# A change to a kernel

A Trainium2 kernel in Tile for eight cores. Each change is traced through the code before it is run; then its result is given, and at the end why.

## The inputs

From the reference program:

~~~python
kernel_name = 'mk_decoder_postln_d1_seqx_r8_aa621c'
~~~

The reference program's inputs, by name, type and shape, before any split over the cores:

~~~text
x: bfloat16 [64, 64, 256]
ctx_1024: bfloat16 [64, 64, 128]
fside_BxSx2_0: bfloat16 [64, 64, 2]
L0_attn_Wq: bfloat16 [256, 256]
L0_attn_bq: bfloat16 [256]
L0_attn_Wk: bfloat16 [256, 256]
L0_attn_bk: bfloat16 [256]
L0_attn_Wv: bfloat16 [256, 256]
L0_attn_bv: bfloat16 [256]
L0_attn_Wo: bfloat16 [256, 256]
L0_attn_bo: bfloat16 [256]
L0_xattn_Wq: bfloat16 [256, 256]
L0_xattn_Wkv: bfloat16 [128, 512]
L0_xattn_Wout: bfloat16 [256, 256]
L0_xattn_bout: bfloat16 [256]
L0_ffn_w_gate: bfloat16 [1024, 256]
L0_ffn_w_up: bfloat16 [1024, 256]
L0_ffn_w_down: bfloat16 [256, 1024]
~~~

## The kernel

This version passes the check below. Parts that the changes do not touch are left out, as marked.

~~~python
import math
import ml_dtypes
import numpy as np
from concourse import mybir
from concourse.kernels.custom_comms.operand import get_peer_info
from concourse.libnrt import PhysicalAddress, logical_to_physical_core_id
BF = mybir.dt.bfloat16
F32 = mybir.dt.float32
ACT = mybir.ActivationFunctionType
ALU = mybir.AluOpType
SH = ("core_a", "core_b", "hbm")
def input_shard_spec():
# ... lines 13 to 17 left out
def _const_tables():
    p = np.arange(128)
    ident = np.eye(128, dtype=np.float32)
    start = 2 ** (-(2 ** (-(math.log2(16) - 3))))
# ... lines 22 to 24 left out
    bias = np.zeros((128, 8, 64), np.float32)
    for pair in range(8):
        for par in range(2):
            rows = slice(64 * par, 64 * par + 64)
            kk = k[rows][:, None]
            bias[rows, pair, :] = np.where(kk <= q[None, :], -4 * slopes[2 * pair + par] * (q[None, :] - kk), -1e5)
    mask = np.zeros((128, 8), np.float32)
    for par in range(2):
        mask[:, par] = (p // 16) % 2 == par
    for c in range(4):
        mask[:, 2 + c] = (p // 8) % 4 == c
    ones_s = np.zeros((128, 32), np.float32)
    ones_s[:64, :16] = 1
    ones_s[64:, 16:] = 1
    ones_x = np.zeros((128, 2, 32), np.float32)
    for ab in range(2):
        ones_x[:64, ab, 16 * ab : 16 * ab + 8] = 1
        ones_x[64:, ab, 16 * ab + 8 : 16 * ab + 16] = 1
    avg = np.full((128, 128), 1.0 / 256, np.float32)
    cm = np.zeros((128, 2, 256), np.float32)
    for ft in range(2):
        cm[:, ft, :] = -1.0 / 256
        cm[p, ft, ft * 128 + p] += 1.0
    sel = np.zeros((128, 2, 128), np.float32)
    for a in range(2):
        for h in range(2):
            for t in range(2):
                cols = np.arange(128) % 8 == a * 4 + h * 2 + t
                sel[a * 2 + h, 0, cols] = 1.0
                sel[4 + a * 2 + h, 1, cols] = -1.0 if t == 0 else 1.0
    one = np.concatenate([ident, mask, bias.reshape(128, 512)], axis=1).astype(ml_dtypes.bfloat16)
    two = np.concatenate(
        [ones_s, ones_x.reshape(128, 64), avg, cm.reshape(128, 512), sel.reshape(128, 256)], axis=1
    ).astype(ml_dtypes.bfloat16)
    small = np.zeros((128, 8), np.float32)
    small[:, 0:6] = mask[:, 0:6]
    small[:, 6] = 1e-5
    return one, two, small
def kernel(tc, ins, outs):
# ... lines 64 to 72 left out
    halves = range(2)
    with tc.sbuf_pool(name="sb", bufs=1) as sb, tc.sbuf_pool(name="wk", bufs=2) as wk, tc.psum_pool(
        name="ps", bufs=1
    ) as ps:
        def unit(name):
            return ps.tile([128, 2, 512], F32, name=name, tag="u", bufs=4)
        xT = sb.tile([128, 2, 512], BF, name="xT")
        wqT = sb.tile([128, 2, 256], BF, name="wqT")
        wkT = sb.tile([128, 2, 256], BF, name="wkT")
        wvT = sb.tile([128, 2, 256], BF, name="wvT")
        cT = sb.tile([128, 1, 512], BF, name="cT")
        wxoT = sb.tile([128, 2, 256], BF, name="wxoT")
        wgT = sb.tile([128, 2, 1024], BF, name="wgT")
        wuT = sb.tile([128, 2, 1024], BF, name="wuT")
        wdT = sb.tile([128, 8, 256], BF, name="wdT")
        one = sb.tile([128, 648], BF, name="one")
        two = sb.tile([128, 992], BF, name="two")
        small = sb.tile([128, 8], F32, name="small")
        pos = sb.tile([128, 4, 2], BF, name="pos")
        wo = sb.tile([128, 2, 256], BF, name="wo")
        wxq = sb.tile([128, 2, 256], BF, name="wxq")
        wkv = sb.tile([128, 1, 512], BF, name="wkv")
        bcol = sb.tile([128, 4, 2], BF, name="bcol")
        nc.scalar.dma_start(out=pos[:], in_=f2d.rearrange("(i p) a -> p i a", p=128))
        nc.scalar.dma_start(out=small[:], in_=small_d[:, :])
        nc.scalar.dma_start(out=bcol[:, 0, :], in_=ins["L0_attn_bq"].rearrange("(t p) -> p t", p=128))
        nc.scalar.dma_start(out=one[:], in_=one_d[:, :])
        nc.sync.dma_start_transpose(xT[:], x2d)
        nc.sync.dma_start_transpose(wqT[:], ins["L0_attn_Wq"][:, :])
        nc.sync.dma_start_transpose(wkT[:], ins["L0_attn_Wk"][:, :])
        nc.sync.dma_start_transpose(wvT[:], ins["L0_attn_Wv"][:, :])
        nc.sync.dma_start(out=two[:], in_=two_d[:, :])
        nc.sync.dma_start(out=wkv[:, 0, :], in_=ins["L0_xattn_Wkv"][:, :])
        nc.sync.dma_start_transpose(cT[:], c2d)
        nc.sync.dma_start(out=wo[:], in_=ins["L0_attn_Wo"].rearrange("(t p) o -> p t o", p=128))
        nc.sync.dma_start(out=wxq[:], in_=ins["L0_xattn_Wq"].rearrange("(t p) o -> p t o", p=128))
        nc.sync.dma_start_transpose(wxoT[:], ins["L0_xattn_Wout"][:, :])
        nc.sync.dma_start_transpose(wgT[:], ins["L0_ffn_w_gate"][:, :])
        nc.sync.dma_start_transpose(wuT[:], ins["L0_ffn_w_up"][:, :])
        nc.sync.dma_start_transpose(wdT[:], ins["L0_ffn_w_down"][:, :])
        for i, nm in enumerate(["L0_attn_bv", "L0_attn_bo", "L0_xattn_bout"]):
            nc.gpsimd.dma_start(out=bcol[:, 1 + i, :], in_=ins[nm].rearrange("(t p) -> p t", p=128))
        ident = one[:, 0:128]
        bmask = one[:, 128:136]
        abias = one[:, 136:648].rearrange("p (t r q) -> p t r q", t=2, r=4)
        ones_s = two[:, 0:32]
        ones_x = two[:, 32:96].rearrange("p (a c) -> p a c", a=2)
        avg = two[:, 96:224]
        cm = two[:, 224:736].rearrange("p (t o) -> p t o", t=2)
        sel = two[:, 736:992].rearrange("p (c o) -> p c o", c=2)
        eps = small[:, 6:7]
        warm = sb.tile([128, 512], BF, name="warm")
        nc.vector.memset(warm[:], 0.0)
        vbd = [sb.tile([128, 4, 8, 32], BF, name=f"vbd{h}") for h in halves]
        vx = [sb.tile([128, 4, 768], BF, name=f"vx{h}") for h in halves]
        brow = sb.tile([128, 2, 256], BF, name="brow")
        onesr = sb.tile([128, 256], BF, name="onesr")
        mhalf = sb.tile([128, 2], F32, name="mhalf")
        nc.vector.memset(vbd[0][:], 0.0)
        nc.vector.memset(vbd[1][:], 0.0)
        nc.vector.memset(brow[:], 0.0)
        nc.gpsimd.memset(onesr[:], 1.0)
        nc.gpsimd.memset(mhalf[:], -0.5)
        for h in halves:
            nc.gpsimd.memset(vx[h][:], 0.0)
        pw = unit("pw")
        for i in range(11):
            nc.tensor.matmul(pw[:, i % 2, :], warm[:, 0:128], warm[:], start=True, stop=True)
        ang = sb.tile([128, 4, 2, 4], F32, name="ang")
        an1 = sb.tile([128, 32], F32, name="an1")
        trg = sb.tile([128, 4, 8], BF, name="trg")
        a3 = ang[:, :, 1, :].rearrange("p i (a h) -> p i a h", a=2)
        nc.vector.tensor_copy(a3[:, :, :, 0], pos[:])
        nc.vector.tensor_scalar(a3[:, :, :, 1], pos[:], 0.01, None, op0=ALU.mult)
        nc.vector.tensor_scalar(ang[:, :, 0, :], ang[:, :, 1, :], math.pi / 2, None, op0=ALU.add)
        angf = ang[:].rearrange("p i c a -> p (i c a)")
        MAGIC = 12582912.0
        nc.vector.tensor_scalar(an1[:], angf, 1.0 / (2 * math.pi), MAGIC, op0=ALU.mult, op1=ALU.add)
        nc.vector.tensor_scalar(an1[:], an1[:], MAGIC, -2 * math.pi, op0=ALU.subtract, op1=ALU.mult)
        nc.vector.tensor_tensor(angf, angf, an1[:], op=ALU.add)
        nc.vector.tensor_scalar(angf, angf, math.pi, -math.pi, op0=ALU.min, op1=ALU.max)
        nc.scalar.activation(trg[:].rearrange("p i c -> p (i c)"), angf, ACT.Sin)
        tc.keep_in_program_order(nc.scalar.preload_act_table_set("natural_log_exp_and_others"))
        qT = [sb.tile([128, 2, 256], BF, name=f"qT{h}") for h in halves]
        kbd = [sb.tile([128, 2, 4, 2, 64], BF, name=f"kbd{h}") for h in halves]
        kxbd = [sb.tile([128, 2, 4, 4, 64], BF, name=f"kxbd{h}") for h in halves]
        qr = [sb.tile([128, 2, 256], BF, name=f"qr{h}") for h in halves]
        x1T = [sb.tile([128, 2, 256], BF, name=f"x1T{h}") for h in halves]
        x2T = [sb.tile([128, 2, 256], BF, name=f"x2T{h}") for h in halves]
        cs = sb.tile([128, 2, 512], BF, name="cs")
# ... lines 163 to 252 stand in the diff
            a = w2.rearrange("p t (f c) -> p t f c", c=2)
            b = w.rearrange("p t (f c) -> p t f c", c=2)
            nc.gpsimd.tensor_copy(a[:, :, :, 0], b[:, :, :, 1])
# ... lines 256 to 541 stand in the diff
            for h in range(2):
                tl = slice(2 * h, 2 * h + 2)
                for arm in tc.SwitchCoreId([mybir.EngineType.Pool, mybir.EngineType.SP], n=256):
                    rank = arm.logical % 8
                    base = arm.logical - rank
                    root = PhysicalAddress.from_phys(logical_to_physical_core_id(base, arm.node_id_4), node_id=arm.node_id_4)
                    if rank:
                        pa = PhysicalAddress.from_phys(int(arm) % 128, node_id=arm.node_id_4)
                        peer = get_peer_info(pa, root)
                        cc.remote_dma(
                            every[:, rank, tl, :],
                            mine[:, tl, :],
                            remote_sem=cc.sems[h],
                            pid=peer.peer_pid,
                            routing_id=peer.peer_routing_id,
                            dma_engine_mask=peer.peer_dma_mask,
                        )
                    else:
                        if h == 0:
                            cc.wait_entry_barrier(synchronizes=[every[:]])
                        total = 0
                        for r in range(1, 8):
                            pa = PhysicalAddress.from_phys(
                                logical_to_physical_core_id(base + r, arm.node_id_4), node_id=arm.node_id_4
                            )
                            total += bin(get_peer_info(pa, root).peer_dma_mask).count("1")
                        cc.wait_inc(cc.sems[h], total, acquire=[every[:, 1:8, tl, :]])
                        nc.sync.dma_start(out=out_v[:, 0, tl, :], in_=mine[:, tl, :])
                        for i in (2 * h, 2 * h + 1):
                            nc.sync.dma_start(out=out_v[:, 1:8, i, :], in_=every[:, 1:8, i, :])
~~~

## The check

Each version is built for the chip and then run in the instruction-level simulator with its race detector on. The run must end, and the outputs must be finite and agree with the reference within bounds. A version can fail by a data race, a semaphore race, a deadlock, NaN or inf, wrong values, a read of memory that it has not written, or a refusal by the build. The simulator fills memory that was never written with NaN and refuses most reads of bytes that still belong to an earlier tile. Tile gives a tile its slot at its first write; tiles of one tag take their slots in the order in which the code first writes them, while other ready work may be reordered; a deadlock over slots is found when the kernel is built.

## Change 1, to the kernel above

~~~diff
--- before.py
+++ after.py
@@ -163,90 +163,8 @@
         woc = sb.tile([128, 2, 256], BF, name="woc")
         wxoc = sb.tile([128, 2, 256], BF, name="wxoc")
         mine = sb.tile([128, 4, 256], BF, name="mine")
-        def proj_qk(h):
-            pq = unit("pq")
-            pk = unit("pk")
-            for w, pp in ((wqT, pq), (wkT, pk)):
-                for ft in range(2):
-                    for kt in range(2):
-                        nc.tensor.matmul(
-                            pp[:, ft, 0:256],
-                            w[:, kt, 128 * ft : 128 * ft + 128],
-                            xT[:, kt, 256 * h : 256 * h + 256],
-                            start=kt == 0,
-                            stop=kt == 1,
-                        )
-            for ft in range(2):
-                nc.vector.tensor_scalar(qT[h][:, ft, :], pq[:, ft, 0:256], bcol[:, 0, ft : ft + 1], None, op0=ALU.add)
-            kc = wk.tile([128, 2, 256], BF, name="kc")
-            nc.scalar.activation(kc[:], pk[:, :, 0:256], ACT.Copy)
-            for par in range(2):
-                nc.vector.tensor_scalar(
-                    kbd[h][:, :, :, par, :],
-                    kc[:].rearrange("p t (b s) -> p t b s", b=4),
-                    small[:, par : par + 1],
-                    None,
-                    op0=ALU.mult,
-                )
-        def proj_v(h):
-            pv = unit("pv")
-            for b in range(4):
-                t0 = 256 * h + 64 * b
-                for kt in range(2):
-                    for par in range(2):
-                        nc.tensor.matmul(
-                            pv[64 * par : 64 * par + 64, 0, 128 * b : 128 * b + 128],
-                            xT[:, kt, t0 : t0 + 64],
-                            wvT[:, kt, :].rearrange("p (r z c) -> p r z c", z=2, c=16)[:, :, par, :],
-                            start=kt == 0,
-                            stop=kt == 1,
-                        )
-            for par in range(2):
-                nc.vector.tensor_copy(
-                    vbd[h][64 * par : 64 * par + 64, :, :, 16 * par : 16 * par + 16],
-                    pv[64 * par : 64 * par + 64, 0, :].rearrange("p (b r c) -> p b r c", b=4, c=16),
-                )
-        def prep_wo():
-            pw = unit("pwo")
-            for it in range(2):
-                for ot in range(2):
-                    nc.tensor.matmul(
-                        pw[:, 0, 256 * it : 256 * it + 256],
-                        wo[:, ot, 128 * it : 128 * it + 128],
-                        cm[:, ot, :],
-                        start=ot == 0,
-                        stop=ot == 1,
-                    )
-            nc.vector.tensor_copy(woc[:].rearrange("p t o -> p (t o)"), pw[:, 0, :])
-            for kt in range(2):
-                nc.tensor.matmul(pw[0:1, 1, 0:256], bcol[:, 1, kt : kt + 1], woc[:, kt, :], start=kt == 0, stop=False)
-            for kt in range(2):
-                nc.tensor.matmul(pw[0:1, 1, 0:256], bcol[:, 2, kt : kt + 1], cm[:, kt, :], start=False, stop=kt == 1)
-            for kt in range(2):
-                nc.tensor.matmul(pw[0:1, 1, 256:512], bcol[:, 3, kt : kt + 1], cm[:, kt, :], start=kt == 0, stop=kt == 1)
-            nc.vector.tensor_copy(brow[0:1, :, :].rearrange("p t o -> p (t o)"), pw[0:1, 1, :])
-        def prep_wxo():
-            pw = unit("pwx")
-            for it in range(2):
-                for ot in range(2):
-                    nc.tensor.matmul(
-                        pw[:, 0, 256 * it : 256 * it + 256],
-                        wxoT[:, ot, 128 * it : 128 * it + 128],
-                        cm[:, ot, :],
-                        start=ot == 0,
-                        stop=ot == 1,
-                    )
-            nc.vector.tensor_copy(wxoc[:].rearrange("p t o -> p (t o)"), pw[:, 0, :])
-        def prep_cs():
-            trT = sb.tile([8, 512], BF, name="trT")
-            pt = unit("ptr")
-            for i in range(4):
-                nc.tensor.matmul(pt[0:8, 0, 128 * i : 128 * i + 128], trg[:, i, :], ident, start=True, stop=True)
-            nc.vector.tensor_copy(trT[:], pt[0:8, 0, :])
-            pc = unit("pc")
-            for c in range(2):
-                nc.tensor.matmul(pc[:, c, :], sel[0:8, c, :], trT[:], start=True, stop=True)
-            nc.scalar.activation(cs[:], pc[:], ACT.Copy)
+        gt = [sb.tile([128, 8, 256], BF, name=f"gt{h}") for h in halves]
+        trT = sb.tile([8, 512], BF, name="trT")
         wk2 = sb.tile([128, 1, 256], BF, name="wk2")
         wxq2 = sb.tile([128, 2, 256], BF, name="wxq2")
         def swap_pairs(w2, w):
@@ -256,286 +174,400 @@
             nc.gpsimd.tensor_copy(a[:, :, :, 1], b[:, :, :, 0])
         swap_pairs(wk2[:], wkv[:, :, 0:256])
         swap_pairs(wxq2[:], wxq[:])
-        def rope(dst, pq, h, eng):
-            t1 = wk.tile([128, 2, 256], BF, name="t1")
-            t2 = wk.tile([128, 2, 256], BF, name="t2")
-            for t, c in ((t1, 0), (t2, 1)):
-                nc.vector.tensor_tensor(
-                    t[:],
-                    pq[:, c, :].rearrange("p (t s) -> p t s", t=2),
-                    cs[:, c, 256 * h : 256 * h + 256].unsqueeze(1).broadcast_to([128, 2, 256]),
-                    op=ALU.mult,
-                )
-            eng.tensor_tensor(dst[:], t1[:], t2[:], op=ALU.add)
-        def cross_k(h):
-            pp = unit("pkx")
-            for c, w in ((0, wkv), (1, wk2)):
+        ops = {}
+        R = {}
+        def op(eng, name, *deps):
+            def add(fn):
+                ops[name] = (eng, deps, fn)
+                return fn
+            return add
+        def mm(out, lhsT, rhs, first, last):
+            nc.tensor.matmul(out, lhsT, rhs, start=first, stop=last, skip_group_check=True)
+        def two_col(ap):
+            return ap.rearrange("p (t s) -> p t s", t=2)
+        @op("P", "tr")
+        def _():
+            pt = R["tr"] = unit("ptr")
+            for i in range(4):
+                mm(pt[0:8, 0, 128 * i : 128 * i + 128], trg[:, i, :], ident, True, True)
+        @op("A", "trT", "tr")
+        def _():
+            nc.scalar.activation(trT[:], R["tr"][0:8, 0, :], ACT.Copy)
+        @op("P", "pc", "trT")
+        def _():
+            pc = R["pc"] = unit("pc")
+            for c in range(2):
+                mm(pc[:, c, :], sel[0:8, c, :], trT[:], True, True)
+        @op("A", "cs", "pc")
+        def _():
+            nc.scalar.activation(cs[:], R["pc"][:], ACT.Copy)
+        def centred(name, w, wc):
+            @op("P", name)
+            def _():
+                pw = R[name] = unit("pw" + name)
+                for it in range(2):
+                    for ot in range(2):
+                        mm(pw[:, 0, 256 * it : 256 * it + 256], w[:, ot, 128 * it : 128 * it + 128], cm[:, ot, :], ot == 0, ot == 1)
+            @op("V", name + "c", name)
+            def _():
+                nc.vector.tensor_copy(wc[:].rearrange("p t o -> p (t o)"), R[name][:, 0, :])
+        centred("wo", wo, woc)
+        centred("wx", wxoT, wxoc)
+        @op("P", "br", "woc")
+        def _():
+            pb = R["br"] = unit("pbr")
+            for kt in range(2):
+                mm(pb[0:1, 0, 0:256], bcol[:, 1, kt : kt + 1], woc[:, kt, :], kt == 0, False)
+            for kt in range(2):
+                mm(pb[0:1, 0, 0:256], bcol[:, 2, kt : kt + 1], cm[:, kt, :], False, kt == 1)
+            for kt in range(2):
+                mm(pb[0:1, 0, 256:512], bcol[:, 3, kt : kt + 1], cm[:, kt, :], kt == 0, kt == 1)
+        @op("V", "brc", "br")
+        def _():
+            nc.vector.tensor_copy(brow[0:1, :, :].rearrange("p t o -> p (t o)"), R["br"][0:1, 0, :])
+        def half_ops(h):
+            H = "AB"[h]
+            tok = slice(256 * h, 256 * h + 256)
+            def hop(eng, name, *deps):
+                return op(eng, H + name, *[d[1:] if d[0] == "*" else H + d for d in deps])
+            r = {}
+            for nm, w in (("q", wqT), ("k", wkT)):
+                @hop("P", nm)
+                def _(nm=nm, w=w):
+                    pp = r[nm] = unit("p" + nm)
+                    for ft in range(2):
+                        for kt in range(2):
+                            mm(pp[:, ft, 0:256], w[:, kt, 128 * ft : 128 * ft + 128], xT[:, kt, tok], kt == 0, kt == 1)
+            @hop("V", "qe", "q")
+            def _():
                 for ft in range(2):
-                    nc.tensor.matmul(
-                        pp[:, c, 256 * ft : 256 * ft + 256],
-                        w[:, 0, 128 * ft : 128 * ft + 128],
-                        cT[:, 0, 256 * h : 256 * h + 256],
-                        start=True,
-                        stop=True,
-                    )
-            kr = wk.tile([128, 2, 256], BF, name="kr")
-            rope(kr, pp, h, nc.gpsimd)
-            for c in range(4):
-                nc.gpsimd.tensor_scalar(
-                    kxbd[h][:, :, :, c, :],
-                    kr[:].rearrange("p t (b s) -> p t b s", b=4),
-                    small[:, 2 + c : 3 + c],
-                    None,
-                    op0=ALU.mult,
-                )
-        def cross_v(h):
-            pv = unit("pvx")
-            for b in range(4):
-                t0 = 256 * h + 64 * b
+                    nc.vector.tensor_scalar(qT[h][:, ft, :], r["q"][:, ft, 0:256], bcol[:, 0, ft : ft + 1], None, op0=ALU.add)
+            @hop("A", "kc", "k")
+            def _():
+                kc = r["kc"] = wk.tile([128, 2, 256], BF, name="kc")
+                nc.scalar.activation(kc[:], r["k"][:, :, 0:256], ACT.Copy)
+            @hop("V", "kb", "kc")
+            def _():
                 for par in range(2):
-                    nc.tensor.matmul(
-                        pv[64 * par : 64 * par + 64, 0, 128 * b : 128 * b + 128],
-                        cT[:, 0, t0 : t0 + 64],
-                        wkv[:, 0, 256:512].rearrange("p (r z c) -> p r z c", z=2, c=8)[:, :, par, :],
-                        start=True,
-                        stop=True,
-                    )
-            for par in range(2):
-                nc.vector.tensor_copy(
-                    vx[h][64 * par : 64 * par + 64, :, :].rearrange("p b (q c) -> p b q c", c=48)[:, :, :, 8 * par : 8 * par + 8],
-                    pv[64 * par : 64 * par + 64, 0, :].rearrange("p (b q c) -> p b q c", b=4, c=8),
-                )
-        def normalize(pol):
-            ln = wk.tile([128, 512], F32, name="ln")
-            nc.scalar.activation(ln[:], pol[:, 1, :], ACT.Ln)
-            r = wk.tile([128, 512], F32, name="r")
-            nc.scalar.activation(r[:], ln[:], ACT.Exp, scale=-1.0)
-            at = wk.tile([128, 2, 256], BF, name="at")
-            nc.vector.tensor_tensor(at[:].rearrange("p t s -> p (t s)"), pol[:, 0, :], r[:], op=ALU.mult)
-            return at
-        def lnorm(pz, dst):
-            sq = wk.tile([128, 512], BF, name="sq")
-            nc.scalar.activation(sq[:], pz[:, 0, :], ACT.Square)
-            yield
-            for ft in range(2):
-                nc.tensor.matmul(pz[:, 1, 0:256], avg, sq[:, 256 * ft : 256 * ft + 256], start=ft == 0, stop=ft == 1)
-            lv = wk.tile([128, 256], F32, name="lv")
-            nc.scalar.activation(lv[:], pz[:, 1, 0:256], ACT.Ln, bias=eps)
-            rs = wk.tile([128, 256], F32, name="rs")
-            nc.scalar.activation(rs[:], lv[:], ACT.Exp, scale=-0.5)
-            nc.vector.tensor_tensor(
-                dst[:],
-                pz[:, 0, :].rearrange("p (t s) -> p t s", t=2),
-                rs[:].unsqueeze(1).broadcast_to([128, 2, 256]),
-                op=ALU.mult,
-            )
-            yield
-        def self_scores(h, pts):
+                    nc.vector.tensor_scalar(
+                        kbd[h][:, :, :, par, :],
+                        r["kc"][:].rearrange("p t (b s) -> p t b s", b=4),
+                        small[:, par : par + 1],
+                        None,
+                        op0=ALU.mult,
+                    )
+            @hop("P", "v")
+            def _():
+                pv = r["v"] = unit("pv")
+                for b in range(4):
+                    t0 = 256 * h + 64 * b
+                    for kt in range(2):
+                        for par in range(2):
+                            mm(
+                                pv[64 * par : 64 * par + 64, 0, 128 * b : 128 * b + 128],
+                                xT[:, kt, t0 : t0 + 64],
+                                wvT[:, kt, :].rearrange("p (r z c) -> p r z c", z=2, c=16)[:, :, par, :],
+                                kt == 0,
+                                kt == 1,
+                            )
+            @hop("V", "ve", "v")
+            def _():
+                for par in range(2):
+                    nc.vector.tensor_copy(
+                        vbd[h][64 * par : 64 * par + 64, :, :, 16 * par : 16 * par + 16],
+                        r["v"][64 * par : 64 * par + 64, 0, :].rearrange("p (b r c) -> p b r c", b=4, c=16),
+                    )
             for rp in range(2):
-                s = unit("s")
-                for r in range(2):
-                    rg = 2 * rp + r
-                    nc.tensor.matmul(
-                        s[:, r, :].rearrange("p (t b q) -> p t b q", t=2, b=4),
-                        ident,
-                        abias[:, :, rg, :].unsqueeze(2).broadcast_to([128, 2, 4, 64]),
-                        start=True,
-                        stop=False,
-                        skip_group_check=True,
-                    )
+                @hop("P", f"s{rp}", "qe", "kb")
+                def _(rp=rp):
+                    s = r["s", rp] = unit("s")
+                    for g in range(2):
+                        mm(
+                            s[:, g, :].rearrange("p (t b q) -> p t b q", t=2, b=4),
+                            ident,
+                            abias[:, :, 2 * rp + g, :].unsqueeze(2).broadcast_to([128, 2, 4, 64]),
+                            True,
+                            False,
+                        )
+                    for ft in range(2):
+                        for b in range(4):
+                            for g in range(2):
+                                rows = slice(32 * (2 * rp + g), 32 * (2 * rp + g) + 32)
+                                mm(
+                                    s[:, g, 256 * ft + 64 * b : 256 * ft + 64 * b + 64],
+                                    kbd[h][rows, ft, b, :, :],
+                                    qT[h][rows, ft, 64 * b : 64 * b + 64],
+                                    False,
+                                    True,
+                                )
+                @hop("A", f"e{rp}", f"s{rp}")
+                def _(rp=rp):
+                    pt = r["pt", rp] = wk.tile([128, 2, 512], BF, name="pt", bufs=8)
+                    nc.scalar.activation(pt[:], r["s", rp][:], ACT.Exp, scale=0.25)
+            @hop("P", "o", "ve", "e0", "e1")
+            def _():
+                pol = r["pol"] = unit("pol")
+                for rg in range(4):
+                    mm(pol[32 * rg : 32 * rg + 32, 1, :], ones_s, r["pt", rg // 2][:, rg % 2, :], True, True)
                 for ft in range(2):
                     for b in range(4):
-                        for r in range(2):
-                            rg = 2 * rp + r
-                            rows = slice(32 * rg, 32 * rg + 32)
-                            nc.tensor.matmul(
-                                s[:, r, 256 * ft + 64 * b : 256 * ft + 64 * b + 64],
-                                kbd[h][rows, ft, b, :, :],
-                                qT[h][rows, ft, 64 * b : 64 * b + 64],
-                                start=False,
-                                stop=True,
-                                skip_group_check=True,
+                        for rg in range(4):
+                            mm(
+                                pol[32 * rg : 32 * rg + 32, 0, 256 * ft + 64 * b : 256 * ft + 64 * b + 64],
+                                vbd[h][:, b, 4 * ft + rg, :],
+                                r["pt", rg // 2][:, rg % 2, 256 * ft + 64 * b : 256 * ft + 64 * b + 64],
+                                True,
+                                True,
                             )
-                pt = wk.tile([128, 2, 512], BF, name="pt", bufs=8)
-                nc.scalar.activation(pt[:], s[:], ACT.Exp, scale=0.25)
-                pts.append(pt)
-                yield
-        def self_out(h, pts):
-            pol = unit("pol")
             for ft in range(2):
+                @hop("P", f"O{ft}", "ve", f"x{2 * ft}e", f"x{2 * ft + 1}e", "vxe")
+                def _(ft=ft):
+                    if ft == 0:
+                        r["POL"] = unit("pol")
+                    pol = r["POL"]
+                    for z in range(2):
+                        for rg in range(4):
+                            mm(
+                                pol[32 * rg : 32 * rg + 32, 1, 256 * ft : 256 * ft + 256],
+                                ones_x[:, z, :],
+                                r["PT", ft, rg // 2][:, rg % 2, 256 * z : 256 * z + 256],
+                                z == 0,
+                                z == 1,
+                            )
+                    for b in range(4):
+                        for z in range(2):
+                            for rg in range(4):
+                                w0 = (4 * ft + rg) * 96 + 32 * z
+                                mm(
+                                    pol[32 * rg : 32 * rg + 32, 0, 256 * ft + 64 * b : 256 * ft + 64 * b + 64],
+                                    vx[h][:, b, w0 : w0 + 32],
+                                    r["PT", ft, rg // 2][:, rg % 2, 256 * z + 64 * b : 256 * z + 64 * b + 64],
+                                    z == 0,
+                                    z == 1,
+                                )
+            for up in range(2):
+                c = (lambda t: t.upper()) if up else (lambda t: t)
+                pk = "POL" if up else "pol"
+                dst = (x2T if up else x1T)[h]
+                @hop("A", c("ln"), "O1" if up else "o")
+                def _(pk=pk, up=up):
+                    ln = r["ln", up] = wk.tile([128, 512], F32, name="ln")
+                    nc.scalar.activation(ln[:], r[pk][:, 1, :], ACT.Ln)
+                @hop("A", c("r"), c("ln"))
+                def _(up=up):
+                    rr = r["r", up] = wk.tile([128, 512], F32, name="r")
+                    nc.scalar.activation(rr[:], r["ln", up][:], ACT.Exp, scale=-1.0)
+                @hop("V", c("at"), c("r"))
+                def _(up=up, pk=pk):
+                    at = r["at", up] = wk.tile([128, 2, 256], BF, name="at")
+                    nc.vector.tensor_tensor(
+                        at[:].rearrange("p t s -> p (t s)"), r[pk][:, 0, :], r["r", up][:], op=ALU.mult
+                    )
+                @hop("P", c("wp"), "*brc", *(["n1"] if up else []))
+                def _(up=up):
+                    pz = r["pz", up] = unit("pz")
+                    for o in range(2):
+                        z = pz[:, 0, 256 * o : 256 * o + 256]
+                        mm(z, brow[:, up, 128 * o : 128 * o + 128], onesr[:], o == 0, False)
+                        if up:
+                            mm(z, ident, x1T[h][:, o, :], False, False)
+                        else:
+                            for kt in range(2):
+                                mm(z, cm[:, kt, 128 * o : 128 * o + 128], xT[:, kt, tok], False, False)
+                @hop("P", c("w"), c("wp"), c("at"), "*wxc" if up else "*woc")
+                def _(up=up):
+                    for o in range(2):
+                        z = r["pz", up][:, 0, 256 * o : 256 * o + 256]
+                        for kt in range(2):
+                            mm(z, (wxoc if up else woc)[:, kt, 128 * o : 128 * o + 128], r["at", up][:, kt, :], False, kt == 1)
+                @hop("A", c("sq"), c("w"))
+                def _(up=up):
+                    sq = r["sq", up] = wk.tile([128, 512], BF, name="sq")
+                    nc.scalar.activation(sq[:], r["pz", up][:, 0, :], ACT.Square)
+                @hop("P", c("av"), c("sq"))
+                def _(up=up):
+                    for ft in range(2):
+                        mm(r["pz", up][:, 1, 0:256], avg, r["sq", up][:, 256 * ft : 256 * ft + 256], ft == 0, ft == 1)
+                @hop("A", c("lv"), c("av"))
+                def _(up=up):
+                    lv = wk.tile([128, 256], F32, name="lv")
+                    nc.scalar.activation(lv[:], r["pz", up][:, 1, 0:256], ACT.Ln, bias=eps)
+                    rs = r["rs", up] = wk.tile([128, 256], F32, name="rs")
+                    nc.scalar.activation(rs[:], lv[:], ACT.Exp, scale=-0.5)
+                @hop("V", "n2" if up else "n1", c("lv"))
+                def _(up=up, dst=dst):
+                    nc.vector.tensor_tensor(
+                        dst[:],
+                        two_col(r["pz", up][:, 0, :]),
+                        r["rs", up][:].unsqueeze(1).broadcast_to([128, 2, 256]),
+                        op=ALU.mult,
+                    )
+            @hop("P", "Q", "n1")
+            def _():
+                pq = r["Q"] = unit("pqx")
+                for c, w in ((0, wxq), (1, wxq2)):
+                    for o in range(2):
+                        for kt in range(2):
+                            mm(pq[:, c, 256 * o : 256 * o + 256], w[:, kt, 128 * o : 128 * o + 128], x1T[h][:, kt, :], kt == 0, kt == 1)
+            @hop("P", "K")
+            def _():
+                pp = r["K"] = unit("pkx")
+                for c, w in ((0, wkv), (1, wk2)):
+                    for ft in range(2):
+                        mm(pp[:, c, 256 * ft : 256 * ft + 256], w[:, 0, 128 * ft : 128 * ft + 128], cT[:, 0, tok], True, True)
+            def rope(dst, pq):
+                t1 = wk.tile([128, 2, 256], BF, name="t1")
+                t2 = wk.tile([128, 2, 256], BF, name="t2")
+                for t, c in ((t1, 0), (t2, 1)):
+                    nc.vector.tensor_tensor(
+                        t[:], two_col(pq[:, c, :]), cs[:, c, tok].unsqueeze(1).broadcast_to([128, 2, 256]), op=ALU.mult
+                    )
+                nc.vector.tensor_tensor(dst[:], t1[:], t2[:], op=ALU.add)
+            @hop("V", "Qr", "Q", "*cs")
+            def _():
+                rope(qr[h], r["Q"])
+            @hop("V", "Kr", "K", "*cs")
+            def _():
+                kr = r["kr"] = wk.tile([128, 2, 256], BF, name="kr")
+                rope(kr, r["K"])
+            @hop("V", "Kb", "Kr")
+            def _():
+                for c in range(4):
+                    nc.vector.tensor_scalar(
+                        kxbd[h][:, :, :, c, :],
+                        r["kr"][:].rearrange("p t (b s) -> p t b s", b=4),
+                        small[:, 2 + c : 3 + c],
+                        None,
+                        op0=ALU.mult,
+                    )
+            @hop("P", "vx")
+            def _():
+                pv = r["vx"] = unit("pvx")
                 for b in range(4):
-                    for rg in range(4):
-                        nc.tensor.matmul(
-                            pol[32 * rg : 32 * rg + 32, 0, 256 * ft + 64 * b : 256 * ft + 64 * b + 64],
-                            vbd[h][:, b, 4 * ft + rg, :],
-                            pts[rg // 2][:, rg % 2, 256 * ft + 64 * b : 256 * ft + 64 * b + 64],
-                            start=True,
-                            stop=True,
+                    t0 = 256 * h + 64 * b
+                    for par in range(2):
+                        mm(
+                            pv[64 * par : 64 * par + 64, 0, 128 * b : 128 * b + 128],
+                            cT[:, 0, t0 : t0 + 64],
+                            wkv[:, 0, 256:512].rearrange("p (r z c) -> p r z c", z=2, c=8)[:, :, par, :],
+                            True,
+                            True,
                         )
-            for rg in range(4):
-                nc.tensor.matmul(pol[32 * rg : 32 * rg + 32, 1, :], ones_s, pts[rg // 2][:, rg % 2, :], start=True, stop=True)
-            at = normalize(pol)
-            yield
-            pz = unit("pz")
-            for o in range(2):
-                z = pz[:, 0, 256 * o : 256 * o + 256]
-                nc.tensor.matmul(z, brow[:, 0, 128 * o : 128 * o + 128], onesr[:], start=True, stop=False)
-                for kt in range(2):
-                    nc.tensor.matmul(z, cm[:, kt, 128 * o : 128 * o + 128], xT[:, kt, 256 * h : 256 * h + 256], start=False, stop=False)
-                for kt in range(2):
-                    nc.tensor.matmul(z, woc[:, kt, 128 * o : 128 * o + 128], at[:, kt, :], start=False, stop=kt == 1)
-            yield from lnorm(pz, x1T[h])
-        def cross_q(h):
-            pq = unit("pqx")
-            for c, w in ((0, wxq), (1, wxq2)):
-                for o in range(2):
-                    for kt in range(2):
-                        nc.tensor.matmul(
-                            pq[:, c, 256 * o : 256 * o + 256],
-                            w[:, kt, 128 * o : 128 * o + 128],
-                            x1T[h][:, kt, :],
-                            start=kt == 0,
-                            stop=kt == 1,
-                        )
-            rope(qr[h], pq, h, nc.vector)
-            yield
-        def cross_scores(h, pts):
-            for ft in range(2):
-                for rp in range(2):
-                    s = unit("s")
-                    for ab in range(2):
+            @hop("V", "vxe", "vx")
+            def _():
+                for par in range(2):
+                    nc.vector.tensor_copy(
+                        vx[h][64 * par : 64 * par + 64, :, :].rearrange("p b (q c) -> p b q c", c=48)[
+                            :, :, :, 8 * par : 8 * par + 8
+                        ],
+                        r["vx"][64 * par : 64 * par + 64, 0, :].rearrange("p (b q c) -> p b q c", b=4, c=8),
+                    )
+            for n in range(4):
+                ft, rp = divmod(n, 2)
+                @hop("P", f"x{n}", "Qr", "Kb")
+                def _(ft=ft, rp=rp):
+                    s = r["S", ft, rp] = unit("s")
+                    for z in range(2):
                         for b in range(4):
-                            for r in range(2):
-                                rg = 2 * rp + r
-                                rows = slice(32 * rg, 32 * rg + 32)
-                                nc.tensor.matmul(
-                                    s[:, r, 256 * ab + 64 * b : 256 * ab + 64 * b + 64],
-                                    kxbd[h][rows, ft, b, 2 * ab : 2 * ab + 2, :],
+                            for g in range(2):
+                                rows = slice(32 * (2 * rp + g), 32 * (2 * rp + g) + 32)
+                                mm(
+                                    s[:, g, 256 * z + 64 * b : 256 * z + 64 * b + 64],
+                                    kxbd[h][rows, ft, b, 2 * z : 2 * z + 2, :],
                                     qr[h][rows, ft, 64 * b : 64 * b + 64],
-                                    start=True,
-                                    stop=True,
+                                    True,
+                                    True,
                                 )
-                    pt = wk.tile([128, 2, 512], BF, name="pt", bufs=8)
-                    nc.scalar.activation(pt[:], s[:], ACT.Exp, scale=1.0 / math.sqrt(8.0))
-                    pts[ft, rp] = pt
-                    yield
-        def cross_out(h, pts):
-            pol = unit("pol")
-            for ft in range(2):
-                for b in range(4):
-                    for ab in range(2):
-                        for rg in range(4):
-                            w0 = (4 * ft + rg) * 96 + 32 * ab
-                            nc.tensor.matmul(
-                                pol[32 * rg : 32 * rg + 32, 0, 256 * ft + 64 * b : 256 * ft + 64 * b + 64],
-                                vx[h][:, b, w0 : w0 + 32],
-                                pts[ft, rg // 2][:, rg % 2, 256 * ab + 64 * b : 256 * ab + 64 * b + 64],
-                                start=ab == 0,
-                                stop=ab == 1,
-                            )
-                for ab in range(2):
-                    for rg in range(4):
-                        nc.tensor.matmul(
-                            pol[32 * rg : 32 * rg + 32, 1, 256 * ft : 256 * ft + 256],
-                            ones_x[:, ab, :],
-                            pts[ft, rg // 2][:, rg % 2, 256 * ab : 256 * ab + 256],
-                            start=ab == 0,
-                            stop=ab == 1,
-                        )
-            at = normalize(pol)
-            yield
-            pz = unit("pz")
-            for o in range(2):
-                z = pz[:, 0, 256 * o : 256 * o + 256]
-                nc.tensor.matmul(z, brow[:, 1, 128 * o : 128 * o + 128], onesr[:], start=True, stop=False)
-                nc.tensor.matmul(z, ident, x1T[h][:, o, :], start=False, stop=False)
-                for kt in range(2):
-                    nc.tensor.matmul(z, wxoc[:, kt, 128 * o : 128 * o + 128], at[:, kt, :], start=False, stop=kt == 1)
-            yield from lnorm(pz, x2T[h])
-        def ffn(h):
-            gt = wk.tile([128, 8, 256], BF, name="gt")
-            for c4 in range(2):
-                pg = unit("pg")
-                pu = unit("pu")
-                for w, pp in ((wgT, pg), (wuT, pu)):
-                    ppr = pp[:].rearrange("p a (c s) -> p (a c) s", c=2)
-                    for c in range(4):
-                        hc = 4 * c4 + c
-                        for kt in range(2):
-                            nc.tensor.matmul(
-                                ppr[:, c, :], w[:, kt, 128 * hc : 128 * hc + 128], x2T[h][:, kt, :], start=kt == 0, stop=kt == 1
-                            )
-                sg = wk.tile([128, 1024], BF, name="sg")
-                yield
-                nc.scalar.activation(sg[:], pg[:].rearrange("p a s -> p (a s)"), ACT.Silu)
-                nc.vector.tensor_tensor(
-                    gt[:, 4 * c4 : 4 * c4 + 4, :].rearrange("p c s -> p (c s)"), sg[:], pu[:].rearrange("p a s -> p (a s)"), op=ALU.mult
-                )
-                yield
-            py = unit("py")
-            st = wk.tile([128, 2, 6], F32, name="st")
-            mv = wk.tile([128, 2, 2], F32, name="mv")
-            ve = wk.tile([128, 2], F32, name="ve")
-            rs3 = wk.tile([128, 2], F32, name="rs3")
+                @hop("A", f"x{n}e", f"x{n}")
+                def _(ft=ft, rp=rp):
+                    pt = r["PT", ft, rp] = wk.tile([128, 2, 512], BF, name="pt", bufs=8)
+                    nc.scalar.activation(pt[:], r["S", ft, rp][:], ACT.Exp, scale=1.0 / math.sqrt(8.0))
+            for c2 in range(4):
+                @hop("P", f"g{c2}", "n2")
+                def _(c2=c2):
+                    pgu = r["g", c2] = unit("pgu")
+                    for k, w in enumerate((wgT, wuT)):
+                        for c in range(2):
+                            hc = 2 * c2 + c
+                            for kt in range(2):
+                                mm(
+                                    pgu[:, k, 256 * c : 256 * c + 256],
+                                    w[:, kt, 128 * hc : 128 * hc + 128],
+                                    x2T[h][:, kt, :],
+                                    kt == 0,
+                                    kt == 1,
+                                )
+                @hop("A", f"m{c2}", f"g{c2}")
+                def _(c2=c2):
+                    sg = r["sg", c2] = wk.tile([128, 512], BF, name="sg", bufs=4)
+                    nc.scalar.activation(sg[:], r["g", c2][:, 0, :], ACT.Silu)
+                @hop("V", f"u{c2}", f"m{c2}")
+                def _(c2=c2):
+                    nc.vector.tensor_tensor(
+                        gt[h][:, 2 * c2 : 2 * c2 + 2, :].rearrange("p c s -> p (c s)"),
+                        r["sg", c2][:],
+                        r["g", c2][:, 1, :],
+                        op=ALU.mult,
+                    )
             for i in range(2):
-                y = py[:, i, 0:256]
                 ts = slice(128 * i, 128 * i + 128)
-                for hc in range(8):
-                    nc.tensor.matmul(y, gt[:, hc, ts], wdT[:, hc, :], start=hc == 0, stop=hc == 7, skip_group_check=True)
-                    if hc == 0:
-                        for ft in range(2):
-                            nc.tensor.matmul(
-                                y[:, 128 * ft : 128 * ft + 128],
-                                x2T[h][:, ft, ts],
-                                ident,
-                                start=False,
-                                stop=False,
-                                skip_group_check=True,
-                            )
-                nc.vector.bn_stats(st[:, i, :], y)
-                nc.vector.bn_aggr(mv[:, i, :], st[:, i, :])
-                nc.vector.tensor_scalar(ve[:, i : i + 1], mv[:, i, 1:2], 1e-5, None, op0=ALU.add)
-                nc.gpsimd.tensor_tensor(rs3[:, i : i + 1], ve[:, i : i + 1], mhalf[:, i : i + 1], op=ALU.pow)
-                nc.vector.tensor_scalar(
-                    mine[:, 2 * h + i, :], y, mv[:, i, 0:1], rs3[:, i : i + 1], op0=ALU.subtract, op1=ALU.mult
-                )
-                yield
-        def chain(h):
-            proj_qk(h)
-            yield
-            pts = []
-            yield from self_scores(h, pts)
-            yield from self_out(h, pts)
-            yield from cross_q(h)
-            ptx = {}
-            yield from cross_scores(h, ptx)
-            yield from cross_out(h, ptx)
-            yield from ffn(h)
-        ab = [chain(0), chain(1)]
-        extra = {
-            "v0": lambda: proj_v(0),
-            "v1": lambda: proj_v(1),
-            "wo": prep_wo,
-            "wx": prep_wxo,
-            "cs": prep_cs,
-            "k0": lambda: cross_k(0),
-            "k1": lambda: cross_k(1),
-            "c0": lambda: cross_v(0),
-            "c1": lambda: cross_v(1),
+                @hop("P", f"d{i}", "u3")
+                def _(i=i, ts=ts):
+                    if i == 0:
+                        r["y"] = unit("py")
+                    y = r["y"][:, i, 0:256]
+                    for hc in range(8):
+                        mm(y, gt[h][:, hc, ts], wdT[:, hc, :], hc == 0, hc == 7)
+                        if hc == 0:
+                            for ft in range(2):
+                                mm(y[:, 128 * ft : 128 * ft + 128], x2T[h][:, ft, ts], ident, False, False)
+                @hop("V", f"st{i}", f"d{i}")
+                def _(i=i):
+                    st = wk.tile([128, 6], F32, name="st")
+                    mv = r["mv", i] = wk.tile([128, 2], F32, name="mv", bufs=4)
+                    ve = wk.tile([128, 1], F32, name="ve")
+                    rs3 = r["rs3", i] = wk.tile([128, 1], F32, name="rs3", bufs=4)
+                    nc.vector.bn_stats(st[:], r["y"][:, i, 0:256])
+                    nc.vector.bn_aggr(mv[:], st[:])
+                    nc.vector.tensor_scalar(ve[:], mv[:, 1:2], 1e-5, None, op0=ALU.add)
+                    nc.gpsimd.tensor_tensor(rs3[:], ve[:], mhalf[:, 0:1], op=ALU.pow)
+                @hop("V", f"y{i}", f"st{i}")
+                def _(i=i):
+                    nc.vector.tensor_scalar(
+                        mine[:, 2 * h + i, :],
+                        r["y"][:, i, 0:256],
+                        r["mv", i][:, 0:1],
+                        r["rs3", i][:],
+                        op0=ALU.subtract,
+                        op1=ALU.mult,
+                    )
+        for h in halves:
+            half_ops(h)
+        order = {
+            "P": "Aq Ak tr Av As0 As1 pc Bq Bk wo Ao Bs0 br Bs1 AK Awp Bv Aw Avx Aav Bo BK Bvx wx Bwp AQ Bw Bav "
+            "Ax0 Ax1 Ax2 Ax3 BQ AO0 AWP Bx0 AO1 Bx1 AW Bx2 AAV Bx3 BO0 Ag0 BO1 BWP Ag1 BW BAV "
+            "Ag2 Ag3 Bg0 Bg1 Ad0 Ad1 Bg2 Bg3 Bd0 Bd1",
+            "A": "Akc trT Ae0 Ae1 Bkc Aln Ar cs Be0 Asq Be1 Alv Bln Br Bsq Blv "
+            "Ax0e Ax1e Ax2e Ax3e Bx0e ALN AR Bx1e ASQ Bx2e ALV Bx3e BLN BR BSQ BLV "
+            "Am0 Am1 Am2 Am3 Bm0 Bm1 Bm2 Bm3",
+            "V": "Aqe Akb Ave Bqe Bkb woc brc Aat AKr AKb Bve An1 Bat AQr Avxe Bn1 BKr BKb wxc BQr Bvxe "
+            "AAT An2 BAT Bn2 Au0 Au1 Au2 Au3 Bu0 Ast0 Bu1 Ast1 Ay0 Ay1 Bu2 Bu3 Bst0 Bst1 By0 By1",
         }
-        order = (
-            "A A A v0 B wo B A B v1 cs A B A k0 B A B c0 A A B k1 A A B wx c1 "
-            "A B A B A B B A B B A B A A A A A A B B B B B B"
-        )
+        todo = {e: o.split() for e, o in order.items()}
+        assert sorted(sum(todo.values(), [])) == sorted(ops), set(ops) ^ set(sum(todo.values(), []))
+        done = set()
         with tc.manual_schedule(engines={mybir.EngineType.PE, mybir.EngineType.Activation, mybir.EngineType.DVE}):
-            for step in order.split():
-                if step in extra:
-                    extra[step]()
-                else:
-                    next(ab["AB".index(step)], None)
-            for g in ab:
-                for _ in g:
-                    pass
+            while any(todo.values()):
+                n0 = len(done)
+                for e in "PAV":
+                    while todo[e]:
+                        eng, deps, fn = ops[todo[e][0]]
+                        assert eng == e
+                        if not all(d in done for d in deps):
+                            break
+                        fn()
+                        done.add(todo[e].pop(0))
+                assert len(done) > n0, {e: t[:1] for e, t in todo.items()}
         every = sb.tile([128, 8, 4, 256], BF, name="every")
         out_v = out.rearrange("b s e -> (b s) e").rearrange("(r i p) e -> p r i e", r=8, p=128)
         with tc.collective(replica_groups=[list(range(8))], shared_outs=[every[:]], sems=2) as cc:
~~~

### Trace

1. Hunks, in order.
 - Hunk 1 removes `proj_qk`, `proj_v`, `prep_wo`, `prep_wxo` and `prep_cs`. It adds `gt` (two tiles in `sb`) and moves `trT` to the outer level.
 - Hunk 2 replaces the generators by a table `ops` with named dependencies, and gives three lists, `order["P"]`, `["A"]`, `["V"]`, one for each of PE, Activation and DVE. A loop emits the ops under `tc.manual_schedule(...)`.
 - Touched: PSUM tag `"u"` (`bufs=4`); wk tags `kc, pt, ln, r, at, sq, lv, rs, t1, t2, kr, sg, st, mv, ve, rs3`; no collective semaphore. `sg` becomes 512 wide with `bufs=4`, and gate and up share one unit `pgu`.

2. Space. `gt` was one wk tag of two slots of 4 KiB; it is now two sb tiles of 4 KiB. `sg` was 2 x 2 KiB and is now 4 x 1 KiB. `trT` existed before. `mv` and `rs3` add a few bytes. No growth worth a sum.

3. Do the lists match the table? The globals are tr, trT, pc, cs, wo, woc, wx, wxc, br, brc, and each appears once. Per half, the lower-case names o, ln, r, at, wp, w, sq, av, lv, n1 have upper-case twins O0/O1, LN, R, AT, WP, W, SQ, AV, LV and n2. `Av` and `AAV` do not collide. `c(...)` is called at definition time, and loop variables are bound as defaults. The `assert sorted(...)` holds.

4. Does the emission loop stall? Round one: P emits Aq Ak tr Av and stops at As0, which needs `qe` and `kb`. A emits Akc trT; V emits Aqe Akb Ave. Round two: P emits As0 As1 pc Bq Bk wo and stops at Ao. A emits Ae0 Ae1 Bkc, and Aln waits for Ao. Later rounds continue likewise, since the named dependencies form no cycle with the lists. This loop does not count PSUM slots, so slots need their own trace.

5. Written bits. `wp` starts with `o == 0` only. The Trainium skill's PSUM page says the first matmul clears the bits of the whole bank on its quadrants, so the o=1 columns find clear bits and overwrite; later matmuls accumulate, and `av` uses bank 1. In `br`, columns 256:512 start after group 0:256 is complete. In `O`, the ft=1 starts clear bits of finished ft=0 columns only; data stays. In `d`, `hc == 0` starts, then the `ident` matmuls and the other hc add. These close.

6. Operands. Matmul outputs stay inside one bank: `pgu[:, k, 256 * c : 256 * c + 256]`, `pc[:, c, :]`. GpSimd now does `swap_pairs` and `pow`, all in SBUF. `trT` is written by ACT before `pc` reads it. `brow` beyond row 0 was zeroed by the earlier memset. Nothing unwritten appears.

7. PSUM slots. `unit` gives `[128, 2, 512]` F32, 4 KiB per partition, two banks; four slots fill all eight banks. Each slot is taken at the first write, all by PE and so in P order. Each engine holds its list order under `tc.manual_schedule`. Question: at every new unit, can one of the four held units be released by A and V without a later P op?
 - Warm `pw` has no reader. Aq, Ak, tr, Av take four slots; Aqe, Akc, trT, Ave free them without further P ops.
 - As0, As1, pc, Bq, Bk, wo: `cs` stands after Aln Ar on A, so pc is held until Ao. As0 and As1 go by Ae0 and Ae1, Bq by Bqe, Bk by Bkc, wo by woc. Only pc stays held; Ao fits.
 - Bs0: after Ao, A runs Aln Ar cs Be0, freeing pc and Bs0. br: Ao's unit is held until Aat, after brc; two held at most.
 - Bs1: A has `Be0 Asq Be1`, so Bs1 is held until Aw. AK: V runs brc Aat AKr, freeing br, Ao and AK. Awp and Bv bring the held set to Bs1, Awp, Bv at worst. It fits.

8. Middle stretch: P reads `Bv Aw Avx Aav Bo BK Bvx wx Bwp AQ Bw Bav`, and V reads `Bve An1 Bat AQr Avxe Bn1 BKr BKb wxc BQr Bvxe`.
 - Aw lets Asq and Be1 run: Bs1 is free. Bve frees Bv.
 - Avx takes a slot; its only reader is Avxe, behind AQr on V.
 - Aav lets Alv and An1 run: the Awp unit is free.
 - Bo takes a slot. Bln and Br follow Alv on A, and Bat follows An1 on V, so Bo is freed.
 - BK takes a slot; its reader BKr is behind AQr, Avxe and Bn1.
 - Bvx takes a slot; its reader Bvxe is behind BQr.
 - wx takes a slot; its reader wxc is behind BKb.
 - Held now: Avx, BK, Bvx, wx. That is four of four.

9. Next P op: Bwp, with `pz = r["pz", up] = unit("pz")` and a first matmul into it. It needs a fifth unit. Can V release one? V's head after Bat is AQr, declared `@hop("V", "Qr", "Q", "*cs")`, which reads `r["Q"]`. That unit is written by AQ, which stands directly after Bwp on P. Hence Bwp waits for Avx, BK, Bvx or wx to be released; all four readers sit behind AQr on V; AQr waits for AQ; AQ waits behind Bwp. ACT cannot help: none of the four units has an ACT reader. This is a closed cycle.

10. Could other work break it? Pool is free to reorder but reads no PSUM. The emission loop records Bwp without regard to slots: `"*brc"` is its only dependency, so its assertion stays quiet. Only a reordering of PE or DVE would break the cycle, and both engines are named in `manual_schedule`. The builder's internals are not printed, but the preserved order is what the context states by name and by its engine list.

11. Remaining places. wk tags: each is first written by one engine in its list order. `pt` has eight slots; the cross scores of A take Ax0e to Ax3e after the four self tiles, which Ao and Bo have read. `kc`, `ln`, `at`, `t1`, `t2` have two slots and are consumed in order. For `rs3`, Pool waits only on `ve`. The collective tail still reads `mine`, which y0 and y1 write for both halves. No fault stands ahead of step 9.

12. Weighing. The slot cycle at Bwp depends on list order, not timing, so it is met on every schedule that keeps the lists. It would be found while the kernel is built, before any run. Races, written bits and operands show nothing earlier. The forecast is a deadlock over the four `"u"` slots; the remaining doubt is whether the scheduler holds DVE and PE strictly to their lists.

Verdict before the run: it deadlocks (chance of passing: 8 in 100).

### Result

The version deadlocked.

~~~text
concourse.bass_interp.DeadlockException: Deadlock detected!
Tile pz_523 (needed by I-524, InstMatmult from kernel.py::185) is waiting for a slot of tag 'u' of pool 'ps' (bufs=4); all of that tag's slots are held by pkx_504, pvx_450, pvx_509, pwwx_518.
If the tiles on a line above must be live at the same time, raise bufs= for their tag or give some of them another tag.
Core 0, ins I-525, InstMatmult from kernel.py::185 deadlocked waiting for instruction I-524, InstMatmult from kernel.py::185 to start in instruction I-525
Core 0, ins I-526, InstMatmult from kernel.py::185 deadlocked waiting for instruction I-525, InstMatmult from kernel.py::185 to start in instruction I-526
Core 0, ins I-543, InstMatmult from kernel.py::185 deadlocked waiting for instruction I-542, InstMatmult from kernels/tile_own_b
~~~

## Trying a fix

Step 9 found it: pz_523, needed by I-524, is Bwp's unit; pvx_450, pkx_504, pvx_509 and pwwx_518 are Avx, BK, Bvx, wx. The later, cut message lines follow. Two slots must open, for Bwp and AQ; moving Avxe, Bvxe and wxc ahead of AQr opens three.

~~~diff
--- before.py
+++ after.py
@@ -551,5 +551,5 @@
             "Ax0e Ax1e Ax2e Ax3e Bx0e ALN AR Bx1e ASQ Bx2e ALV Bx3e BLN BR BSQ BLV "
             "Am0 Am1 Am2 Am3 Bm0 Bm1 Bm2 Bm3",
-            "V": "Aqe Akb Ave Bqe Bkb woc brc Aat AKr AKb Bve An1 Bat AQr Avxe Bn1 BKr BKb wxc BQr Bvxe "
+            "V": "Aqe Akb Ave Bqe Bkb woc brc Aat AKr AKb Bve An1 Avxe Bat Bvxe wxc AQr Bn1 BKr BKb BQr "
             "AAT An2 BAT Bn2 Au0 Au1 Au2 Au3 Bu0 Ast0 Bu1 Ast1 Ay0 Ay1 Bu2 Bu3 Bst0 Bst1 By0 By1",
         }
~~~

At Bwp only BK is still held; Bwp and AQ make three, AQr frees AQ, and Bav lets Bn1 and BKr free the others. Recounting the rest of the lists gives at most three held, as at Ag1 with Ag0 and BWP. Every name still appears once, and the moved readers need only vx or wx. No space is added. Left-out lines and later faults hidden by the build stop, such as wrong values, remain the risk. Chance of passing: 88 in 100.

The patched version passed the check.

The pass confirms that the moved readers open enough of the four slots and that this build hid no second fault that the check finds; no chip ran it. The patch cures the cycle in the list `order["V"]`. All three lists remain and no dependency is added. It gives up AQr's place ahead of Avxe, Bvxe and wxc on DVE, but P already places their matmuls before AQ. No other place shows the fault.

## Why change 1 failed

The rule: with fixed lists, a unit that PE opens must find a slot that is free already, or whose remaining uses can all end without the PE op that opens the unit or any PE op after it. It follows from the stated slot behaviour and the message. The earlier kernel wrote these readers directly behind their matmuls, in `cross_v`, `cross_k` and `prep_wxo`. The set `done` counts named dependencies only, so the emission loop cannot see slots.

On a chip. The build stops while the instructions are being ordered, so no program exists and nothing reaches a chip.

The trace in hindsight. Steps 8 and 9 decided it, and both hold. Two side remarks are inexact. In step 5, the ft=1 starts of `O` in bank 0 also clear bits of finished ft=1 columns of an earlier `b`, which is harmless too. In step 11, `rs3` is first written by Pool, which has no list; its four slots hold all four of its tiles, so nothing turns on it. Step 10 took it from the engine list that `tc.manual_schedule` holds PE and DVE to their lists, and step 12 kept that as its doubt. The deadlock agrees with it, and so does the pass of the patched version, which changed only the order on DVE.

To carry over. When a change fixes the order of several engines by separate lists, count the units of each PSUM tag at every new unit on PE. Where all slots are held, check that all the remaining uses of some holder can run without the PE op that opens the new unit or any PE op after it.
